# A change to a kernel

A Trainium2 kernel in raw Bass. Each change is traced through the code before it is run; then its result is given, and at the end why.

## The inputs

From the reference program:

~~~python
kernel_name = 'mk_macaron_d2_jaxref_r8_eb6f60'
~~~

The reference program's inputs, by name, type and shape:

~~~text
L0_attn_x: float32 [32, 256, 128]
L0_attn_splat_centers: float32 [16, 16, 8]
L0_attn_splat_deltas: float32 [16, 16, 8]
L0_attn_splat_log_scales: float32 [16, 16]
L0_attn_splat_log_amplitudes: float32 [16, 16]
L0_attn_movement_scale: float32 []
L0_attn_temperature: float32 []
L0_attn_qkv_w: float32 [384, 128]
L0_attn_out_w: float32 [128, 128]
L0_ffn_W1: float32 [128, 32]
L0_ffn_b1: float32 [32]
L0_ffn_W2: float32 [32, 8]
L0_ffn_b2: float32 [8]
L0_ffn_Wa: float32 [8, 128, 512]
L0_ffn_Wb: float32 [8, 512, 128]
L1_attn_W: float32 [128, 384]
L1_attn_b: float32 [384]
L1_ffn_Win: float32 [128, 64]
L1_ffn_bin_: float32 [64]
L1_ffn_W1: float32 [64, 16]
L1_ffn_b1: float32 [64, 16]
L1_ffn_W2: float32 [64, 16]
L1_ffn_b2: float32 [64]
L1_ffn_Wout: float32 [64, 128]
L1_ffn_bout: float32 [128]
~~~

## The kernel

This version passes the check below. Parts that the changes do not touch are left out, as marked.

~~~python
import math
from contextlib import ExitStack
import concourse.bass as bass
from concourse import mybir
F32 = mybir.dt.float32
F16 = mybir.dt.float16
BF16 = mybir.dt.bfloat16
I32 = mybir.dt.int32
U32 = mybir.dt.uint32
ALU = mybir.AluOpType
ACT = mybir.ActivationFunctionType
AX = mybir.AxisListType
P = 128
SAMPLES = 32
TOKENS = 256
TILES = TOKENS // P
EPS = 1e-5
ZONES, ZONE_HIDDEN, TOP_K, ROUTER_H = 8, 512, 3, 32
CHUNKS = ZONE_HIDDEN // P
# ... lines 20 to 23 left out
GROUP = 32
# ... lines 25 to 35 left out
QUARTER = SPLINES // 2
CHUNK_KNOTS = P // QUARTER
MASKED = -9000000000000000.0
# ... lines 39 to 44 stand in the diff
class Chain:
    def __init__(self, engine, semaphore, base=0):
        self.engine, self.semaphore, self.base, self.n = engine, semaphore, base, 0
    def __call__(self, instruction):
        self.n += 1
        instruction.then_inc(self.semaphore, 1)
        self.engine.wait_ge(self.semaphore, self.base + self.n)
def tile_of(x_res, sample, tile=None):
    if isinstance(sample, int):
        rows = x_res[:, TILES * sample:TILES * (sample + 1), :]
    else:
        rows = x_res[:, bass.ds(sample * TILES, TILES), :]
    return rows if tile is None else rows[:, tile, :]
class RowNorm:
    def __init__(self, nc, s, ctx, stage, buffers, depth=2):
        sb, sem = sb_maker(nc, ctx), sem_maker(nc, ctx, stage)
        self.nc, self.s = nc, s
        self.stats = sb(stage + "_stats", [P, TILES, 6], F32)
        self.moments = [sb(f"{stage}_moments{i}", [P, TILES, 2], F32) for i in range(depth)]
        self.shifted = sb(stage + "_shifted", [P, TILES], F32)
        self.rstd = [sb(f"{stage}_rstd{i}", [P, TILES], F32) for i in range(depth)]
        self.out = [sb(f"{stage}_normed{i}", [P, TILES, P], F32) for i in range(buffers)]
        self.stats_ready, self.moments_ready, self.shifted_ready, self.rstd_ready, self.ready = (
            sem(n) for n in ("stats_ready", "moments_ready", "shifted_ready", "rstd_ready", "norm_ready"))
    def statistics(self, dve, b, parity):
# ... lines 70 to 73 left out
        value = b + 1 if isinstance(b, int) else dve.to_reg(b + 1)
# ... lines 75 to 79 left out
    def power(self, pool, b, parity):
        pool.wait_ge(self.moments_ready, b + 1)
        wait(pool, self.rstd_ready, b)
        self.nc.gpsimd.tensor_tensor(self.shifted[:, :], self.moments[parity][:, :, 1], self.s.eps[:, 0:TILES],
                                     ALU.add).then_inc(self.shifted_ready, 1)
        pool.wait_ge(self.shifted_ready, b + 1)
        wait(pool, self.ready, b - 1)
        self.nc.gpsimd.tensor_tensor(self.rstd[parity][:, :], self.shifted[:, :], self.s.minus_half[:, 0:TILES],
                                     ALU.pow).then_inc(self.rstd_ready, 1)
    def powers(self, pool, after=None):
        def power(b, parity):
            self.power(pool, b, parity)
# ... lines 92 to 102 left out
    def apply(self, dve, b, parity, out):
        dve.wait_ge(self.rstd_ready, b + 1)
        for t in range(TILES):
            last = self.nc.vector.tensor_scalar(out[:, t, :], tile_of(self.s.x_res, b, t),
                                                self.moments[parity][:, t, 0:1], self.rstd[parity][:, t:t + 1],
                                                ALU.subtract, ALU.mult)
        last.then_inc(self.ready, 1)
class PairNorm:
    def __init__(self, nc, s, ctx, stage, buffers):
        sb, sem = sb_maker(nc, ctx), sem_maker(nc, ctx, stage)
        self.nc, self.s = nc, s
        self.stats = sb(stage + "_stats", [P, PAIR, 6], F32)
        self.moments = [sb(f"{stage}_moments{i}", [P, PAIR, 2], F32) for i in range(2)]
        self.shifted = sb(stage + "_shifted", [P, PAIR], F32)
        self.rstd = [sb(f"{stage}_rstd{i}", [P, PAIR], F32) for i in range(2)]
        self.out = [sb(f"{stage}_normed{i}", [P, PAIR, P], F32) for i in range(buffers)]
        self.stats_ready, self.moments_ready, self.shifted_ready, self.rstd_ready, self.ready = (
            sem(n) for n in ("stats_ready", "moments_ready", "shifted_ready", "rstd_ready", "norm_ready"))
# ... lines 121 to 125 left out
        value = p + 1 if isinstance(p, int) else dve.to_reg(p + 1)
# ... lines 127 to 131 left out
    def power(self, pool, p, parity):
        pool.wait_ge(self.moments_ready, p + 1)
        wait(pool, self.rstd_ready, p)
        self.nc.gpsimd.tensor_tensor(self.shifted[:, :], self.moments[parity][:, :, 1], self.s.eps[:, :],
                                     ALU.add).then_inc(self.shifted_ready, 1)
        pool.wait_ge(self.shifted_ready, p + 1)
        wait(pool, self.ready, p - 1)
        self.nc.gpsimd.tensor_tensor(self.rstd[parity][:, :], self.shifted[:, :], self.s.minus_half[:, :],
                                     ALU.pow).then_inc(self.rstd_ready, 1)
    def apply(self, dve, p, parity, out):
        dve.wait_ge(self.rstd_ready, p + 1)
        for t in range(PAIR):
            last = self.nc.vector.tensor_scalar(out[:, t, :], pair_of(self.s.x_res, p, t),
                                                self.moments[parity][:, t, 0:1], self.rstd[parity][:, t:t + 1],
                                                ALU.subtract, ALU.mult)
        last.then_inc(self.ready, 1)
def pair_of(x_res, p, tile=None):
    if isinstance(p, int):
        rows = x_res[:, PAIR * p:PAIR * (p + 1), :]
    else:
        rows = x_res[:, bass.ds(p * PAIR, PAIR), :]
# ... lines 153 to 158 left out
def sb_maker(nc, ctx):
    return lambda name, shape, dt: ctx.enter_context(nc.sbuf_tensor(name, shape, dt))
def ps_maker(nc, ctx):
    return lambda name, shape: ctx.enter_context(nc.psum_tensor(name, shape, F32))
SPENT = []
def sem_maker(nc, ctx, stage):
    def make(name):
        SPENT.append(nc.alloc_semaphore(f"{stage}_{name}"))
        return SPENT[-1]
    return make
# ... lines 169 to 172 left out
def load_and_constants(nc, s, a):
    with ExitStack() as ctx:
        sem = sem_maker(nc, ctx, "load")
# ... lines 176 to 200 left out
        for half in range(2):
# ... lines 202 to 217 left out
        with nc.Block() as block:
            @block.sync
            def _(sp):
                for dst, src in loads[:2]:
                    sp.dma_start(dst, src, allow_slow_non_contiguous=True).then_inc(loaded, 16)
                sp.dma_start(s.x_res[:, :, :],
                             a["L0_attn_x"].rearrange("b (t p) d -> p (b t) d", p=P)).then_inc(s.x_loaded, 16)
                for dst, src in loads[2::3]:
                    sp.dma_start(dst, src, allow_slow_non_contiguous=True).then_inc(loaded, 16)
                sp.wait_ge(loaded, 16 * (len(loads) - len(loads[4::3])))
                sp.wait_ge(loaded_by_pool, 16 * len(loads[4::3]))
            @block.scalar
            def _(act):
                for dst, src in loads[3::3]:
                    act.dma_start(dst, src, allow_slow_non_contiguous=True).then_inc(loaded, 16)
            @block.gpsimd
            def _(pool):
# ... lines 235 to 246 left out
            @block.vector
            def _(dve):
# ... lines 249 to 254 stand in the diff
                nc.vector.memset(s.ones16[:, :], 1.0)
                nc.vector.memset(s.zero_cols[:, :], 0.0)
                for quarter in (1, 3):
                    nc.vector.memset(s.spline_b2[quarter * QUARTER:(quarter + 1) * QUARTER, :], 0.0)
def prepare_zones(nc, s):
    with ExitStack() as ctx:
        sb, ps, sem = sb_maker(nc, ctx), ps_maker(nc, ctx), sem_maker(nc, ctx, "zonew")
        row_max = sb("zonew_row_max", [P, 2], F32)
        all_max = sb("zonew_all_max", [1, 2], F32)
        power = sb("zonew_power", [1, 2], F32)
        powers = sb("zonew_powers", [P, 2], F32)
# ... lines 266 to 268 left out
        maxima, turned, power_ready, spread_ready, links = (
            sem(n) for n in ("maxima", "turned", "power_ready", "spread_ready", "links"))
        with nc.Block() as block:
            @block.vector
            def _(dve):
# ... lines 274 to 278 left out
                dve.wait_ge(turned, 1)
# ... lines 280 to 298 left out
            def _(pe):
                pe.wait_ge(maxima, 1)
                for k in range(2):
                    last = nc.tensor.matmul(spread[0:1, k * P:(k + 1) * P], row_max[:, k:k + 1], s.ident32[:, :],
                                            start=True, stop=True)
                last.then_inc(turned, 1)
                pe.wait_ge(power_ready, 1)
                nc.tensor.matmul(spread[:, 0:2], s.ones_row[:, :], power[:, :],
                                 start=True, stop=True).then_inc(spread_ready, 1)
def prepare_splats(nc, s):
    with ExitStack() as ctx:
        sb, ps, sem = sb_maker(nc, ctx), ps_maker(nc, ctx), sem_maker(nc, ctx, "splatw")
# ... lines 311 to 326 left out
        turned = ps("splatw_turned", [P, 4 * P])
        consts = ps("splatw_consts", [P, 2, P])
        (transposed, act_done, temp_ready, links, wide_ready, consts_ready) = (
            sem(n) for n in ("transposed", "act_done", "temp_ready", "links", "wide_ready", "consts_ready"))
# ... lines 331 to 344 left out
            def _(act):
                nc.scalar.activation(scales[:, :], s.log_scales[:, :], ACT.Exp).then_inc(act_done, 1)
                nc.scalar.activation(sig[:, :], s.movement[:, :], ACT.Sigmoid).then_inc(act_done, 1)
                act.wait_ge(temp_ready, 1)
                nc.scalar.activation(log_temp[:, :], temp[:, :], ACT.Ln).then_inc(act_done, 1)
# ... lines 350 to 412 left out
def prepare_splines(nc, s):
    with ExitStack() as ctx:
        sb, ps, sem = sb_maker(nc, ctx), ps_maker(nc, ctx), sem_maker(nc, ctx, "splinew")
        own_spline = sb("splinew_own_spline", [P, QUARTER], F32)
        slot = sb("splinew_slot", [P, QUARTER], F32)
# ... lines 418 to 421 left out
        links, rows_ready, bias_ready = (sem(n) for n in ("links", "rows_ready", "bias_ready"))
        with nc.Block() as block:
            @block.vector
            def _(dve):
# ... lines 426 to 446 left out
            def _(sp):
                sp.wait_ge(s.x_loaded, 16)
            @block.tensor
            def _(pe):
                pe.wait_ge(rows_ready, 1)
                for quarter, kept in enumerate(((), (), (), (1, 3))):
# ... lines 453 to 455 left out
                                         start=(n == 0), stop=(n == len(kept) - 1))
                    if not kept:
# ... lines 458 to 523 stand in the diff
        best = sb(stage + "_best", [SAMPLES, 8], F32)
        best_at = sb(stage + "_best_at", [SAMPLES, 8], U32)
        column = sb(stage + "_column", [SAMPLES, 4], F32)
        zone_number = sb(stage + "_zone_number", [SAMPLES, TOP_K], F32)
# ... lines 528 to 546 stand in the diff
                                 start=False, stop=True).then_inc(logits_ready, 1)
                pe.wait_ge(chosen, 1)
                for k in range(TOP_K):
                    to = slice(k * SAMPLES, (k + 1) * SAMPLES)
                    nc.tensor.matmul(spread[:, to], weights[:, k, :], s.ident32[0:SAMPLES, 0:SAMPLES],
                                     start=True, stop=True)
                    last = nc.tensor.matmul(numbers[:, to], zone_number[:, k:k + 1],
                                            s.ident32[0:SAMPLES, 0:SAMPLES], start=True, stop=True)
# ... lines 555 to 560 stand in the diff
                act.wait_ge(max_ready, 1)
                nc.scalar.activation(probs[:, :], logits[:, :], ACT.Exp, bias=column[:, MAX:MAX + 1],
# ... lines 563 to 568 stand in the diff
                nc.vector.tensor_reduce(column[:, MAX:MAX + 1], logits[:, :], AX.X, ALU.max,
                                        negate=True).then_inc(max_ready, 1)
                dve.wait_ge(exp_ready, 1)
                link(nc.vector.reciprocal(column[:, INVERSE:INVERSE + 1], column[:, SUM:SUM + 1]))
                link(nc.vector.tensor_scalar(probs[:, :], probs[:, :], column[:, INVERSE:INVERSE + 1], None, ALU.mult))
# ... lines 574 to 578 left out
                nc.vector.tensor_scalar(weights[:, :, :], best[:, 0:TOP_K].unsqueeze(2).to_broadcast([SAMPLES, TOP_K, P]),
                                        column[:, INVERSE:INVERSE + 1], None, ALU.mult).then_inc(chosen, 1)
                dve.wait_ge(spread_ready, 1)
# ... lines 582 to 584 left out
                for digit, number, to in ((1, number_row[:, 1, :], SAMPLES), (2, number_row[:, 2, :], SAMPLES),
                                          (TOP_K, number_row[:, 0, 1:SAMPLES], SAMPLES - 1),
                                          (TOP_K + 1, number_row[:, 1, 1:SAMPLES], SAMPLES - 1)):
                    link(nc.vector.scalar_tensor_tensor(code[:, 0:to], number, float(ZONES ** digit), code[:, 0:to],
                                                        ALU.mult, ALU.add))
                nc.vector.tensor_copy(s.zone_code[:, :], code[:, :])
# ... lines 591 to 617 stand in the diff
                    last.then_inc(first, 1)
                def second_product(u, b, k, parity, zone):
                    pe.wait_ge(split, u + 1)
                    if k == 0:
                        wait(pe, added, b - 1)
# ... lines 623 to 631 left out
                def turn_back(b, parity):
                    pe.wait_ge(copied, b + 1)
                    for t in range(TILES):
# ... lines 635 to 683 stand in the diff
                    scale = s.unit_scale[:, bass.ds(b + k * SAMPLES, 1)]
                    nc.vector.tensor_scalar(hid_hi[k][:, :, :], hidden[k][:, :, :], scale, None,
                                            ALU.mult).then_inc(high, 1)
                    dve.wait_ge(high, u + 1)
                    nc.vector.scalar_tensor_tensor(hid_lo[k][:, :, :], hidden[k][:, :, :], scale,
# ... lines 689 to 718 stand in the diff
        linear = sb(stage + "_linear", [P, 2, TOKENS], F32)
        square = sb(stage + "_square", [P, 2, TOKENS], F32)
        queries, keys = ([sb(f"{stage}_{n}{i}", [P, FTILES, TOKENS], F32) for i in range(DEEP)]
# ... lines 722 to 731 left out
        (normt_done, linear_done, values_done, features_half, features_done, fill_done, negmax_turned, logits_done,
         mix_done, parts_turned, mixed_turned, out_done) = (
            sem(n) for n in ("normt_done", "linear_done", "values_done", "features_half", "features_done", "fill_done",
                             "negmax_turned", "logits_done", "mix_done", "parts_turned", "mixed_turned", "out_done"))
        normt_kept, linear_kept, queries_kept, keys_kept, exp_done, parts_kept, mixed_kept = (
            sem(n) for n in ("normt_kept", "linear_kept", "queries_kept", "keys_kept", "exp_done", "parts_kept",
                             "mixed_kept"))
        values_kept, max_done, shifted, shared, added, link_share = (
            sem(n) for n in ("values_kept", "max_done", "shifted", "shared", "added", "link_share"))
        squared, centered_ready = sem("squared"), sem("centered_ready")
        def misc_left(engine, of, user):
            slot, n = of - LEAD[user], ORDER.index(user)
            while True:
                slot, n = slot - (n == 0), (n - 1) % len(ORDER)
                name, of = ORDER[n], slot + LEAD[ORDER[n]]
# ... lines 747 to 750 left out
            semaphore, count = {"values": (values_kept, of + 1), "normed": (normt_kept, of + 1),
                                "linear": (linear_kept, of + 1), "parts1": (shared, 2 * of + 2),
                                "mixed": (mixed_kept, of + 1), "out": (added, of + 1),
                                "shift0": (shifted, 2 * of + 1), "parts0": (shared, 2 * of + 1),
# ... lines 755 to 765 stand in the diff
            return not isinstance(b, int) or 0 <= b + lead < SAMPLES
        def head_rows(g):
            return slice(GROUP * g, GROUP * (g + 1))
        with nc.Block() as block:
            @block.tensor
            def _(pe):
                def turn_norm(b):
                    pe.wait_ge(norm_ready, b + 1)
# ... lines 774 to 997 left out
            def _(dve):
                def statistics(b, at):
                    wait(dve, norm_ready, b - DEEP + 1)
                    norm.statistics(dve, b, at)
# ... lines 1002 to 1019 left out
                def share(b, half):
                    dve.wait_ge(parts_turned, 2 * b + half + 1)
                    link = Chain(dve, link_share, 2 * b + half)
                    parts = misc_ps[:, :].rearrange("p (k n c) -> p k n c", k=TILES, c=GROUP)
# ... lines 1024 to 1028 left out
                def add(b):
                    dve.wait_ge(out_done, b + 1)
                    rows = tile_of(s.x_res, b)
                    nc.vector.tensor_tensor(rows, rows, misc_ps[:, 0:TOKENS].rearrange("p (t d) -> p t d", t=TILES),
                                            ALU.add).then_inc(added, 1)
                def slot(b, at):
                    after = (at + 1) % DEEP
# ... lines 1036 to 1052 left out
                    if one:
                        shift(b + 1, after, 1)
                    if two:
                        maxima(b + 2, (1, 2))
                    if own:
# ... lines 1058 to 1063 stand in the diff
            @block.gpsimd
            def _(pool):
                def apply(b, at):
                    pool.wait_ge(norm.rstd_ready, b + 1)
                    wait(pool, norm_ready, b)
                    nc.gpsimd.tensor_tensor(centered[:, :, :], tile_of(s.x_res, b),
                                            norm.moments[at][:, :, 0:1].to_broadcast([P, TILES, P]),
                                            ALU.subtract).then_inc(centered_ready, 1)
                    pool.wait_ge(centered_ready, b + 1)
                    wait(pool, normt_done, b)
# ... lines 1074 to 1079 stand in the diff
                                            ALU.mult).then_inc(squared, 1)
                def slot(b, at):
                    if there(b, 2):
                        make_squares(b + 2)
# ... lines 1084 to 1089 stand in the diff
    WIDE = 2 * TOKENS
    ROUNDS = (((0, 0), (0, 1), (1, 0), (1, 1)), ((0, 2), (0, 3), (1, 2), (1, 3)))
    with ExitStack() as ctx:
        sb, ps, sem = sb_maker(nc, ctx), ps_maker(nc, ctx), sem_maker(nc, ctx, stage)
        norm = PairNorm(nc, s, ctx, stage, 2)
        normed, norm_ready = norm.out, norm.ready
# ... lines 1096 to 1099 left out
        turned = ps(stage + "_turned", [P, WIDE])
# ... lines 1101 to 1104 left out
        (turned_ready, normt_ready, inner_a_ready, inner_b_ready, inner_b_kept, bent_act, bent_dve, bent_pool,
         summed_ready, summed_kept, result_ready, biased, added, stored) = (
            sem(n) for n in ("turned_ready", "normt_ready", "inner_a_ready", "inner_b_ready", "inner_b_kept",
                             "bent_act", "bent_dve", "bent_pool", "summed_ready", "summed_kept", "result_ready",
                             "biased", "added", "stored"))
        with nc.Block() as block:
            def run(engine, *steps):
                ahead = max(lead for _, lead in steps)
                def turn(p, at):
                    for step, lead in steps:
                        if not isinstance(p, int) or 0 <= p + lead < PAIRS:
                            step(p + lead, (at + lead) % 2)
# ... lines 1117 to 1124 left out
            def _(dve):
                def statistics(p, parity):
                    norm.statistics(dve, p, parity)
                def apply(p, parity):
                    wait(dve, turned_ready, p - 1)
                    norm.apply(dve, p, parity, normed[parity])
# ... lines 1131 to 1141 left out
                def add(p, parity):
                    dve.wait_ge(result_ready, p + 1)
                    dve.wait_ge(biased, p + 1)
                    rows = pair_of(s.x_res, p)
                    nc.vector.tensor_tensor(rows, rows, result[parity][:, :].rearrange("p (t d) -> p t d", t=PAIR),
                                            ALU.add).then_inc(added, 1)
# ... lines 1148 to 1151 left out
                def power(p, parity):
                    norm.power(pool, p, parity)
# ... lines 1154 to 1233 left out
                def _(sp):
                    rows = out.rearrange("b (t p) d -> p (b t) d", p=P)
                    with sp.Fori(0, PAIRS, 1) as p:
                        sp.wait_ge(added, p + 1)
                        sp.dma_start(rows[:, bass.ds(p * PAIR, PAIR), :], pair_of(s.x_res, p)).then_inc(stored, 16)
                    sp.wait_ge(stored, 16 * PAIRS)
def causal_attention(nc, s, stage):
    BLOCKS = ((0, 0), (1, 0), (1, 1))
    V_BUFFERS = 4
    with ExitStack() as ctx:
        sb, ps, sem = sb_maker(nc, ctx), ps_maker(nc, ctx), sem_maker(nc, ctx, stage)
        norm = RowNorm(nc, s, ctx, stage, 2)
        normed, norm_ready = norm.out, norm.ready
# ... lines 1247 to 1262 left out
            sem(n) for n in ("turned", "normt_ready", "qk_done", "v_done", "qk_ready", "v_ready",
                             "scores_done", "max_ready", "exp_done", "probst_done", "probst_ready",
                             "result_done", "added", "link_sum"))
        SPANS = (slice(0, P), slice(P, 3 * P))
        DIAGONAL = (slice(0, P), slice(2 * P, 3 * P))
        with nc.Block() as block:
            def run(engine, *steps):
                ahead = max(lead for _, lead in steps)
                def turn(b, at):
                    for step, lead in steps:
                        if not isinstance(b, int) or 0 <= b + lead < SAMPLES:
                            step(b + lead, (at + lead) % 2, (at + lead) % V_BUFFERS)
# ... lines 1275 to 1283 left out
                def statistics(b, parity, buf):
                    norm.statistics(dve, b, parity)
                def apply(b, parity, buf):
                    wait(dve, turned, b - 1)
                    norm.apply(dve, b, parity, normed[parity])
# ... lines 1289 to 1313 left out
            def _(pool):
                norm.powers(pool)
# ... lines 1316 to 1363 left out
            def _(act):
# ... lines 1365 to 1377 left out
                def scores(b, parity, buf):
                    act.wait_ge(max_ready, b + 1)
                    wait(act, probst_done, b - 1)
                    for t in range(TILES):
                        last = nc.scalar.activation(probs[parity][:, SPANS[t]], scores_ps[parity][:, SPANS[t]], ACT.Exp,
                                                    bias=neg_max[parity][:, t:t + 1],
                                                    accum_out=sums[parity][:, t:t + 1])
                    last.then_inc(exp_done, 1)
                def keep_probs(b, parity, buf):
                    act.wait_ge(probst_done, b + 1)
                    wait(act, result_done, b - 1)
                    nc.scalar.activation(probs_t[parity][:, :], probst_ps[:, 0:3 * P],
                                         ACT.Copy).then_inc(probst_ready, 1)
                run(act, (keep_normed, 4), (keep_probs, 0), (scores, 1), (projections, 3))
def build(nc, a, out):
    with ExitStack() as ctx:
        sb = sb_maker(nc, ctx)
# ... lines 1395 to 1403 stand in the diff
        s.row_index = sb("row_index", [P, 1], I32)
        s.ones_row = sb("ones_row", [1, P], F32)
        s.eps = sb("eps", [P, PAIR], F32)
        s.minus_half = sb("minus_half", [P, PAIR], F32)
        s.wa_hi, s.wa_lo, s.wb_hi, s.wb_lo = (
            sb(name, [P, ZONES * ZONE_HIDDEN], F16) for name in ("wa_hi", "wa_lo", "wb_hi", "wb_lo"))
        s.router_w1 = sb("router_w1", [P, ROUTER_H], F32)
# ... lines 1411 to 1438 left out
        with ExitStack() as setup:
# ... lines 1440 to 1454 left out
            s.bout_row = st("bout_row", [1, P], F32)
            load_and_constants(nc, s, a)
# ... lines 1457 to 1468 stand in the diff
        splines(nc, s, "spline_a")
        causal_attention(nc, s, "causal")
# ... lines 1471 to 1492 left out
~~~

## The check

Each version is built for the chip and then run in the instruction-level simulator with its race detector on. The run must end, and the outputs must be finite and agree with the reference within bounds. A version can fail by a data race, a semaphore race, a deadlock, NaN or inf, wrong values, a read of memory that it has not written, or a refusal by the build. The simulator fills memory that was never written with NaN and refuses most reads of bytes that still belong to an earlier tile.

## Change 1, to the kernel above

~~~diff
--- before.py
+++ after.py
@@ -39,6 +39,13 @@
 def wait(engine, semaphore, value):
     if isinstance(value, int) and value <= 0:
         return
+    engine.wait_ge(semaphore, value)
+def settle(engine, semaphore, value):
+    if isinstance(value, int):
+        wait(engine, semaphore, value)
+        return
+    value = engine.to_reg(value)
+    engine.wait_ge(semaphore, 1)
     engine.wait_ge(semaphore, value)
 def pairs(engine, first, end):
     return engine.Fori(first, end - 1, 2)
@@ -249,6 +256,8 @@
                 nc.vector.memset(s.ones_row[:, :], 1.0)
                 nc.vector.memset(s.eps[:, :], EPS)
                 nc.vector.memset(s.minus_half[:, :], -0.5)
+                nc.vector.memset(s.half[:, :], 0.5)
+                nc.vector.memset(s.minus_ones[:, :], -1.0)
                 nc.vector.memset(s.neg_max[:, :, :, :], 0.0)
                 nc.vector.memset(s.values[:, :, :, :, 0:SUM_COLUMN + 1], 1.0)
                 nc.vector.memset(s.values[:, :, :, :, SUM_COLUMN + 1:GROUP], 0.0)
@@ -458,66 +467,42 @@
                         nc.tensor.matmul(out, s.zero_cols[:, :], s.relu_bias[:, 0, 0:1], start=True, stop=True)
                 nc.tensor.matmul(out_bias[:, :], s.ones_row[:, :], half_row[:, :],
                                  start=True, stop=True).then_inc(bias_ready, 1)
-def zone_norm(nc, s, stage):
+class Moments:
+    def __init__(self, nc, s, ctx, stage, samples):
+        sb, sem = sb_maker(nc, ctx), sem_maker(nc, ctx, stage)
+        self.nc, self.s, self.tiles = nc, s, TILES * samples
+        self.stats = [sb(f"{stage}_zone_stats{i}", [P, self.tiles, 6], F32) for i in range(2)]
+        self.moments = [sb(f"{stage}_zone_moments{i}", [P, self.tiles, 2], F32) for i in range(2)]
+        self.shifted = sb(stage + "_zone_shifted", [P, self.tiles], F32)
+        self.stats_ready, self.moments_ready, self.mean_ready, self.shifted_ready, self.rstd_ready = (
+            sem("zone_" + n) for n in ("stats_ready", "moments_ready", "mean_ready", "shifted_ready", "rstd_ready"))
+    def statistics(self, dve, n):
+        rows = self.s.x_res[:, n * self.tiles:(n + 1) * self.tiles, :]
+        for t in range(self.tiles):
+            last = self.nc.vector.bn_stats(self.stats[n % 2][:, t, :], rows[:, t, :])
+        last.then_inc(self.stats_ready, 1)
+        dve.wait_ge(self.stats_ready, n + 1)
+        wait(dve, self.rstd_ready, n - 1)
+        for t in range(self.tiles):
+            last = self.nc.vector.bn_aggr(self.moments[n % 2][:, t, :], self.stats[n % 2][:, t, :])
+        last.then_inc(self.moments_ready, 1)
+    def power(self, pool, n):
+        nc, s = self.nc, self.s
+        columns = slice(n * self.tiles, (n + 1) * self.tiles)
+        pool.wait_ge(self.moments_ready, n + 1)
+        wait(pool, self.rstd_ready, n)
+        nc.gpsimd.tensor_copy(s.mean[:, columns], self.moments[n % 2][:, :, 0])
+        nc.gpsimd.tensor_tensor(self.shifted[:, :], self.moments[n % 2][:, :, 1],
+                                s.eps[:, 0:1].to_broadcast([P, self.tiles]), ALU.add).then_inc(self.shifted_ready, 1)
+        pool.wait_ge(self.shifted_ready, n + 1)
+        nc.gpsimd.tensor_tensor(s.rstd[:, columns], self.shifted[:, :],
+                                s.minus_half[:, 0:1].to_broadcast([P, self.tiles]),
+                                ALU.pow).then_inc(self.rstd_ready, 1)
+def route(nc, s, stage, few=0):
     with ExitStack() as ctx:
         sb, ps, sem = sb_maker(nc, ctx), ps_maker(nc, ctx), sem_maker(nc, ctx, stage)
-        norm = RowNorm(nc, s, ctx, stage, 2)
-        normed, norm_ready = norm.out, norm.ready
-        turned = [ps(f"{stage}_turned{i}", [P, 512]) for i in range(2)]
-        turned_ready, high_ready, parts_ready = (
-            sem(n) for n in ("turned_ready", "high_ready", "parts_ready"))
-        with nc.Block() as block:
-            @block.vector
-            def _(dve):
-                def apply(b, parity):
-                    wait(dve, turned_ready, b - 1)
-                    norm.apply(dve, b, parity, normed[parity])
-                    dve.wait_ge(norm_ready, b + 1)
-                    rows = tile_of(s.x_res, b)
-                    nc.vector.scalar_tensor_tensor(rows, normed[parity][:, :, :], 0.5, rows, ALU.mult, ALU.add)
-                def low(b, parity):
-                    dve.wait_ge(high_ready, b + 1)
-                    nc.vector.tensor_tensor(s.norm_lo[:, bass.ds(b, 1), :], turned[parity][:, 0:TOKENS],
-                                            s.norm_hi[:, bass.ds(b, 1), :], ALU.subtract).then_inc(parts_ready, 1)
-                norm.statistics(dve, 0, 0)
-                norm.statistics(dve, 1, 1)
-                apply(0, 0)
-                with pairs(dve, 1, SAMPLES - 1) as i:
-                    for step, parity in ((0, 1), (1, 0)):
-                        norm.statistics(dve, i + step + 1, 1 - parity)
-                        apply(i + step, parity)
-                        low(i + step - 1, 1 - parity)
-                apply(SAMPLES - 1, 1)
-                low(SAMPLES - 2, 0)
-                low(SAMPLES - 1, 1)
-            @block.gpsimd
-            def _(pool):
-                norm.powers(pool)
-            @block.tensor
-            def _(pe):
-                def transpose(b, parity):
-                    pe.wait_ge(norm_ready, b + 1)
-                    wait(pe, parts_ready, b - 1)
-                    for t in range(TILES):
-                        last = nc.tensor.transpose(turned[parity][:, t * P:(t + 1) * P],
-                                                   normed[parity][:, t, :], s.ident32[:, :])
-                    last.then_inc(turned_ready, 1)
-                transpose(0, 0)
-                transpose(1, 1)
-                with pairs(pe, 2, SAMPLES) as i:
-                    for parity in range(2):
-                        transpose(i + parity, parity)
-            @block.scalar
-            def _(act):
-                with pairs(act, 0, SAMPLES) as i:
-                    for parity in range(2):
-                        b = i + parity
-                        act.wait_ge(turned_ready, b + 1)
-                        nc.scalar.activation(s.norm_hi[:, bass.ds(b, 1), :], turned[parity][:, 0:TOKENS], ACT.Copy,
-                                             accum_out=s.pooled[:, bass.ds(b, 1)]).then_inc(high_ready, 1)
-def route(nc, s, stage):
-    with ExitStack() as ctx:
-        sb, ps, sem = sb_maker(nc, ctx), ps_maker(nc, ctx), sem_maker(nc, ctx, stage)
+        mean_rstd = sb(stage + "_mean_rstd", [P, SAMPLES * TILES], F32)
+        pooled = sb(stage + "_pooled", [P, 2, SAMPLES], F32)
         hidden = sb(stage + "_hidden", [ROUTER_H, SAMPLES], F32)
         logits = sb(stage + "_logits", [SAMPLES, ZONES], F32)
         probs = sb(stage + "_probs", [SAMPLES, ZONES], F32)
@@ -528,19 +513,44 @@
         weights = sb(stage + "_weights", [SAMPLES, TOP_K, P], F32)
         number_row = sb(stage + "_number_row", [1, TOP_K, SAMPLES], F32)
         code = sb(stage + "_code", [1, SAMPLES], F32)
+        pooled_ps = ps(stage + "_pooled_ps", [P, 2, SAMPLES])
         hidden_ps = ps(stage + "_hidden_ps", [ROUTER_H, SAMPLES])
         logits_ps = ps(stage + "_logits_ps", [SAMPLES, ZONES])
         spread = ps(stage + "_spread", [P, UNITS])
         numbers = ps(stage + "_numbers", [1, UNITS])
-        hidden_in, hidden_ready, logits_ready, max_ready, exp_ready, chosen, spread_ready, links = (
-            sem(n) for n in ("hidden_in", "hidden_ready", "logits_ready", "max_ready", "exp_ready", "chosen",
-                             "spread_ready", "links"))
+        (products_ready, pooled_in, pooled_ready, hidden_in, hidden_ready, logits_ready, max_ready, exp_ready, chosen,
+         spread_ready, links) = (
+            sem(n) for n in ("products_ready", "pooled_in", "pooled_ready", "hidden_in", "hidden_ready", "logits_ready",
+                             "max_ready", "exp_ready", "chosen", "spread_ready", "links"))
+        moments = Moments(nc, s, ctx, stage, few) if few else None
+        parts = SAMPLES // few if few else 1
         MAX, SUM, TOP_SUM, INVERSE = range(4)
         with nc.Block() as block:
+            @block.gpsimd
+            def _(pool):
+                for n in range(parts if few else 0):
+                    moments.power(pool, n)
             @block.tensor
             def _(pe):
-                nc.tensor.matmul(hidden_ps[:, :], s.router_w1[:, :], s.pooled[:, :],
-                                 start=True, stop=True).then_inc(hidden_in, 1)
+                for n in range(parts):
+                    if few:
+                        pe.wait_ge(moments.rstd_ready, n + 1)
+                    for b in range(n * SAMPLES // parts, (n + 1) * SAMPLES // parts):
+                        for t in range(TILES):
+                            row = TILES * b + t
+                            nc.tensor.matmul(pooled_ps[:, 0, b:b + 1], s.x_res[:, row, :], s.rstd[:, row:row + 1],
+                                             start=(t == 0), stop=(t == TILES - 1))
+                pe.wait_ge(products_ready, 1)
+                for t in range(TILES):
+                    last = nc.tensor.matmul(pooled_ps[:, 1, :], s.minus_ones[:, :],
+                                            mean_rstd[:, :].rearrange("p (b t) -> p t b", t=TILES)[:, t, :],
+                                            start=(t == 0), stop=(t == TILES - 1))
+                last.then_inc(pooled_in, 1)
+                pe.wait_ge(pooled_ready, 1)
+                for n in range(2):
+                    last = nc.tensor.matmul(hidden_ps[:, :], s.router_w1[:, :], pooled[:, n, :],
+                                            start=(n == 0), stop=(n == 1))
+                last.then_inc(hidden_in, 1)
                 pe.wait_ge(hidden_ready, 1)
                 nc.tensor.matmul(logits_ps[:, :], hidden[:, :], s.router_w2[:, :], start=True, stop=False)
                 nc.tensor.matmul(logits_ps[:, :], s.ones_row[:, 0:SAMPLES], s.router_b2[:, :],
@@ -555,6 +565,8 @@
                 last.then_inc(spread_ready, 1)
             @block.scalar
             def _(act):
+                act.wait_ge(pooled_in, 1)
+                nc.scalar.activation(pooled[:, :, :], pooled_ps[:, :, :], ACT.Copy).then_inc(pooled_ready, 1)
                 act.wait_ge(hidden_in, 1)
                 nc.scalar.activation(hidden[:, :], hidden_ps[:, :], ACT.Tanh, bias=s.router_b1[:, :],
                                      scale=1.0 / TOKENS).then_inc(hidden_ready, 1)
@@ -563,6 +575,12 @@
                                      accum_out=column[:, SUM:SUM + 1]).then_inc(exp_ready, 1)
             @block.vector
             def _(dve):
+                for n in range(parts if few else 0):
+                    moments.statistics(dve, n)
+                if few:
+                    dve.wait_ge(moments.rstd_ready, parts)
+                nc.vector.tensor_tensor(mean_rstd[:, :], s.mean[:, :], s.rstd[:, :],
+                                        ALU.mult).then_inc(products_ready, 1)
                 link = Chain(dve, links)
                 dve.wait_ge(logits_ready, 1)
                 link(nc.vector.tensor_copy(logits[:, :], logits_ps[:, :]))
@@ -591,27 +609,72 @@
 def zones(nc, s, stage):
     with ExitStack() as ctx:
         sb, ps, sem = sb_maker(nc, ctx), ps_maker(nc, ctx), sem_maker(nc, ctx, stage)
+        centered = sb(stage + "_centered", [P, TILES, P], F32)
+        normed = [sb(f"{stage}_normed{i}", [P, TILES, P], F32) for i in range(2)]
+        half = sb(stage + "_half", [P, TILES, P], F32)
+        norm_hi = [sb(f"{stage}_norm_hi{i}", [P, TOKENS], F16) for i in range(2)]
+        norm_lo = [sb(f"{stage}_norm_lo{i}", [P, TOKENS], F16) for i in range(2)]
         hidden = [sb(f"{stage}_hidden{i}", [P, CHUNKS, TOKENS], F32) for i in range(TOP_K)]
         hid_hi = [sb(f"{stage}_hid_hi{i}", [P, CHUNKS, TOKENS], F16) for i in range(TOP_K)]
         hid_lo = [sb(f"{stage}_hid_lo{i}", [P, CHUNKS, TOKENS], F16) for i in range(TOP_K)]
         result = [sb(f"{stage}_result{i}", [P, TOKENS], F32) for i in range(2)]
-        hidden_ps = [ps(f"{stage}_hidden_ps{i}", [P, CHUNKS, TOKENS]) for i in range(TOP_K)]
+        turned = [ps(f"{stage}_turned{i}", [P, TOKENS]) for i in range(2)]
+        hidden_ps = [ps(f"{stage}_hidden_ps{i}", [P, CHUNKS, TOKENS]) for i in range(2)]
         result_ps = [ps(f"{stage}_result_ps{i}", [P, 2, TOKENS]) for i in range(2)]
+        centered_ready, norm_ready, half_ready, x_ready, norm_turned, norm_high, norm_parts = (
+            sem(n) for n in ("centered_ready", "norm_ready", "half_ready", "x_ready", "norm_turned", "norm_high",
+                             "norm_parts"))
         first, gelu_done, split, high, second, copied, turned_ready, added = (
             sem(n) for n in ("first", "gelu_done", "split", "high", "second", "copied", "turned_ready", "added"))
+        LOOP_END = SAMPLES - 3
         with nc.Block() as block:
+            @block.gpsimd
+            def _(pool):
+                def norm(b, parity):
+                    rows = tile_of(s.x_res, b)
+                    columns = bass.ds(b * TILES, TILES)
+                    settle(pool, norm_ready, b)
+                    nc.gpsimd.tensor_tensor(centered[:, :, :], rows,
+                                            s.mean[:, columns].unsqueeze(2).to_broadcast([P, TILES, P]),
+                                            ALU.subtract).then_inc(centered_ready, 1)
+                    settle(pool, centered_ready, b + 1)
+                    settle(pool, norm_turned, b - 1)
+                    nc.gpsimd.tensor_tensor(normed[parity][:, :, :], centered[:, :, :],
+                                            s.rstd[:, columns].unsqueeze(2).to_broadcast([P, TILES, P]),
+                                            ALU.mult).then_inc(norm_ready, 1)
+                    pool.wait_ge(norm_ready, b + 1)
+                    wait(pool, x_ready, b)
+                    nc.gpsimd.tensor_tensor(half[:, :, :], normed[parity][:, :, :],
+                                            s.half[:, 0:1].unsqueeze(2).to_broadcast([P, TILES, P]),
+                                            ALU.mult).then_inc(half_ready, 1)
+                    settle(pool, half_ready, b + 1)
+                    nc.gpsimd.tensor_tensor(rows, rows, half[:, :, :], ALU.add).then_inc(x_ready, 1)
+                norm(0, 0)
+                norm(1, 1)
+                with pairs(pool, 2, SAMPLES) as i:
+                    for parity in range(2):
+                        norm(i + parity, parity)
             @block.tensor
             def _(pe):
                 def zones_of(b):
                     code = pe.value_load(s.zone_code[0:1, bass.ds(b, 1)], min_val=0,
                                          max_val=ZONES ** (TOP_K + 2) - 1)
                     return [(code // ZONES ** k) % ZONES for k in range(TOP_K + 2)]
-                def first_product(u, b, zone, k):
-                    wait(pe, gelu_done, u - TOP_K + 1)
-                    x_hi, x_lo = s.norm_hi[:, bass.ds(b, 1), :], s.norm_lo[:, bass.ds(b, 1), :]
+                def turn(b, parity):
+                    pe.wait_ge(norm_ready, b + 1)
+                    wait(pe, norm_parts, b - 1)
+                    for t in range(TILES):
+                        last = nc.tensor.transpose(turned[parity][:, t * P:(t + 1) * P], normed[parity][:, t, :],
+                                                   s.ident32[:, :])
+                    last.then_inc(norm_turned, 1)
+                def first_product(u, b, zone, k, of, to):
+                    wait(pe, gelu_done, u - 1)
+                    if k == 0:
+                        pe.wait_ge(norm_parts, b + 1)
+                    x_hi, x_lo = norm_hi[of][:, :], norm_lo[of][:, :]
                     for c in range(CHUNKS):
                         at = bass.ds(zone * ZONE_HIDDEN + c * P, P)
-                        out = hidden_ps[k][:, c, :]
+                        out = hidden_ps[to][:, c, :]
                         nc.tensor.matmul(out, s.wa_hi[:, at], x_hi, start=True, stop=False)
                         nc.tensor.matmul(out, s.wa_hi[:, at], x_lo, start=False, stop=False)
                         last = nc.tensor.matmul(out, s.wa_lo[:, at], x_hi, start=False, stop=True)
@@ -635,49 +698,69 @@
                         last = nc.tensor.transpose(result_ps[parity][:, 1, t * P:(t + 1) * P],
                                                    result[parity][:, t * P:(t + 1) * P], s.ident32[:, :])
                     last.then_inc(turned_ready, 1)
-                def sample(b, parity, is_first=False, is_last=False):
+                def sample(b, parity, is_first=False, is_last=False, turns=True):
                     chosen = zones_of(b)
                     for k in range(TOP_K):
                         u = TOP_K * b + k
                         if not (is_last and k > 0):
-                            first_product(u + 2, b if k == 0 else b + 1, chosen[k + 2], (k + 2) % TOP_K)
+                            first_product(u + 2, b if k == 0 else b + 1, chosen[k + 2], (k + 2) % TOP_K,
+                                          parity if k == 0 else 1 - parity, (parity + k) % 2)
                         second_product(u, b, k, parity, chosen[k])
+                        if k == 0 and turns:
+                            turn(b + 2, parity)
                         if k == 1 and not is_first:
                             turn_back(b - 1, 1 - parity)
                 start_zones = zones_of(0)
+                turn(0, 0)
+                turn(1, 1)
                 for k in range(2):
-                    first_product(k, 0, start_zones[k], k)
+                    first_product(k, 0, start_zones[k], k, 0, k)
                 sample(0, 0, is_first=True)
-                with pairs(pe, 1, SAMPLES - 1) as i:
+                with pairs(pe, 1, LOOP_END) as i:
                     sample(i, 1)
                     sample(i + 1, 0)
-                sample(SAMPLES - 1, 1, is_last=True)
+                sample(SAMPLES - 3, 1)
+                sample(SAMPLES - 2, 0, turns=False)
+                sample(SAMPLES - 1, 1, is_last=True, turns=False)
                 turn_back(SAMPLES - 1, 1)
             @block.scalar
             def _(act):
-                def gelu(u, k):
+                def keep_high(b, parity):
+                    act.wait_ge(norm_turned, b + 1)
+                    nc.scalar.activation(norm_hi[parity][:, :], turned[parity][:, :], ACT.Copy).then_inc(norm_high, 1)
+                def gelu(u, k, of):
                     act.wait_ge(first, u + 1)
                     wait(act, split, u - TOP_K + 1)
-                    nc.scalar.activation(hidden[k][:, :, :], hidden_ps[k][:, :, :], ACT.Gelu_apprx_tanh,
+                    nc.scalar.activation(hidden[k][:, :, :], hidden_ps[of][:, :, :], ACT.Gelu_apprx_tanh,
                                          scale=s.gelu_scale[:, :]).then_inc(gelu_done, 1)
                 def copy_result(b, parity):
                     act.wait_ge(second, TOP_K * (b + 1))
                     wait(act, turned_ready, b - 1)
                     nc.scalar.activation(result[parity][:, :], result_ps[parity][:, 0, :], ACT.Copy,
                                          scale=s.zone_out_scale[:, :]).then_inc(copied, 1)
-                def sample(b, parity, is_first=False):
+                def sample(b, parity, is_first=False, turns=True):
                     for k in range(TOP_K):
-                        gelu(TOP_K * b + k, k)
+                        gelu(TOP_K * b + k, k, (parity + k) % 2)
                         if k == 1 and not is_first:
                             copy_result(b - 1, 1 - parity)
+                    if turns:
+                        keep_high(b + 2, parity)
+                keep_high(0, 0)
+                keep_high(1, 1)
                 sample(0, 0, is_first=True)
                 sample(1, 1)
-                with pairs(act, 2, SAMPLES) as i:
+                with pairs(act, 2, SAMPLES - 2) as i:
                     sample(i, 0)
                     sample(i + 1, 1)
+                sample(SAMPLES - 2, 0, turns=False)
+                sample(SAMPLES - 1, 1, turns=False)
                 copy_result(SAMPLES - 1, 1)
             @block.vector
             def _(dve):
+                def keep_low(b, parity):
+                    dve.wait_ge(norm_high, b + 1)
+                    nc.vector.tensor_tensor(norm_lo[parity][:, :], turned[parity][:, :], norm_hi[parity][:, :],
+                                            ALU.subtract).then_inc(norm_parts, 1)
                 def split_unit(u, b, k):
                     dve.wait_ge(gelu_done, u + 1)
                     wait(dve, second, u - TOP_K + 1)
@@ -689,30 +772,38 @@
                                                    hid_hi[k][:, :, :], ALU.mult, ALU.subtract).then_inc(split, 1)
                 def add(b, parity):
                     dve.wait_ge(turned_ready, b + 1)
+                    dve.wait_ge(x_ready, b + 1)
                     rows = tile_of(s.x_res, b)
                     nc.vector.tensor_tensor(rows, rows,
                                             result_ps[parity][:, 1, :].rearrange("p (t d) -> p t d", t=TILES),
                                             ALU.add).then_inc(added, 1)
-                def sample(b, parity, is_first=False):
+                def sample(b, parity, is_first=False, turns=True):
                     for k in range(TOP_K):
                         split_unit(TOP_K * b + k, b, k)
-                        if k == 2 and not is_first:
-                            add(b - 1, 1 - parity)
+                    if turns:
+                        keep_low(b + 2, parity)
+                    if not is_first:
+                        add(b - 1, 1 - parity)
+                keep_low(0, 0)
+                keep_low(1, 1)
                 sample(0, 0, is_first=True)
-                with pairs(dve, 1, SAMPLES - 1) as i:
+                with pairs(dve, 1, LOOP_END) as i:
                     sample(i, 1)
                     sample(i + 1, 0)
-                sample(SAMPLES - 1, 1)
+                sample(SAMPLES - 3, 1)
+                sample(SAMPLES - 2, 0, turns=False)
+                sample(SAMPLES - 1, 1, turns=False)
                 add(SAMPLES - 1, 1)
 def splat_attention(nc, s, stage):
     DEEP = 3
     MISC = (("linear", 2), ("out", -2), ("values", 1), ("parts1", -1), ("mixed", -1), ("shift0", 1), ("shift1", 1),
             ("parts0", 0), ("normed", 3))
-    FIRST, LAST = -4, 2
+    FIRST, LOOP, LAST = -4, 5, 2
     LEAD, ORDER = dict(MISC), [name for name, _ in MISC]
     with ExitStack() as ctx:
         sb, ps, sem = sb_maker(nc, ctx), ps_maker(nc, ctx), sem_maker(nc, ctx, stage)
         norm = RowNorm(nc, s, ctx, stage, 1, DEEP)
+        ended = RowNorm(nc, s, ctx, stage + "_ended", 0, DEEP)
         normed, norm_ready = norm.out[0], norm.ready
         centered = sb(stage + "_centered", [P, TILES, P], F32)
         normed_t = [sb(f"{stage}_normed_t{i}", [P, TOKENS], F32) for i in range(DEEP)]
@@ -755,11 +846,11 @@
                                 "shift1": (shifted, 2 * of + 2)}[name]
             engine.wait_ge(semaphore, count)
         def run(engine, slot):
-            for b in range(FIRST, LAST):
+            for b in range(FIRST, LOOP):
                 slot(b, b % DEEP)
-            with engine.Fori(LAST, SAMPLES - 6 - (DEEP - 1), DEEP) as i:
+            with engine.Fori(LOOP, SAMPLES - 6 - (DEEP - 1), DEEP) as i:
                 for n in range(DEEP):
-                    slot(i + n, (LAST + n) % DEEP)
+                    slot(i + n, (LOOP + n) % DEEP)
             for b in range(SAMPLES - 6, SAMPLES + LAST):
                 slot(b, b % DEEP)
         def there(b, lead):
@@ -1058,6 +1149,9 @@
                         share(b, 0)
                     if there(b, 4):
                         statistics(b + 4, after)
+                    if there(b, -2):
+                        settle(dve, added, b - 1)
+                        ended.statistics(dve, b - 2, after)
                     if two:
                         maxima(b + 2, (3,))
                 run(dve, slot)
@@ -1074,6 +1168,11 @@
                     nc.gpsimd.tensor_tensor(normed[:, :, :], centered[:, :, :],
                                             norm.rstd[at][:, :].unsqueeze(2).to_broadcast([P, TILES, P]),
                                             ALU.mult).then_inc(norm_ready, 1)
+                def keep_moments(b, at):
+                    columns = slice(TILES * b, TILES * (b + 1)) if isinstance(b, int) else bass.ds(b * TILES, TILES)
+                    settle(pool, ended.rstd_ready, b + 1)
+                    nc.gpsimd.tensor_copy(s.mean[:, columns], ended.moments[at][:, :, 0])
+                    nc.gpsimd.tensor_copy(s.rstd[:, columns], ended.rstd[at][:, :]).then_inc(ended.ready, 1)
                 def make_squares(b):
                     pool.wait_ge(linear_kept, b + 1)
                     nc.gpsimd.tensor_tensor(square[:, :, :], linear[:, :, :], linear[:, :, :],
@@ -1084,6 +1183,9 @@
                     if there(b, 3):
                         norm.power(pool, b + 3, at)
                         apply(b + 3, at)
+                    if there(b, -2):
+                        ended.power(pool, b - 2, (at + 1) % DEEP)
+                        keep_moments(b - 2, (at + 1) % DEEP)
                 run(pool, slot)
 def splines(nc, s, stage, out=None):
     PAIRS = SAMPLES // 2
@@ -1395,9 +1497,10 @@
         s = Store()
         s.x_loaded = ctx.enter_context(nc.semaphore("x_loaded"))
         s.x_res = sb("x_res", [P, SAMPLES * TILES, P], F32)
-        s.norm_hi = sb("norm_hi", [P, SAMPLES, TOKENS], F16)
-        s.norm_lo = sb("norm_lo", [P, SAMPLES, TOKENS], F16)
-        s.pooled = sb("pooled", [P, SAMPLES], F32)
+        s.mean = sb("mean", [P, SAMPLES * TILES], F32)
+        s.rstd = sb("rstd", [P, SAMPLES * TILES], F32)
+        s.half = sb("half", [P, 1], F32)
+        s.minus_ones = sb("minus_ones", [P, P], F32)
         s.ident32 = sb("ident32", [P, P], F32)
         s.ident16 = sb("ident16", [P, P], F16)
         s.causal = sb("causal", [P, P], BF16)
@@ -1457,12 +1560,10 @@
             prepare_zones(nc, s)
             prepare_splats(nc, s)
             prepare_splines(nc, s)
-        zone_norm(nc, s, "norm_a")
-        route(nc, s, "route_a")
+        route(nc, s, "route_a", few=8)
         zones(nc, s, "zones_a")
         recycle(nc)
         splat_attention(nc, s, "splat")
-        zone_norm(nc, s, "norm_b")
         route(nc, s, "route_b")
         zones(nc, s, "zones_b")
         recycle(nc)
~~~

### Trace

1. The diff in order.
- `settle` is new: with a register value it waits for 1, then for the value.
- Load: memsets of `s.half`, `s.minus_ones`.
- `zone_norm` goes; `Moments` comes (16 tiles per part when `few=8`).
- `route`: a Pool block, `pooled_ps`, `mean_rstd`, `pooled`, and three semaphores.
- `zones`: Pool normalises; `turned` is two `[P, TOKENS]` PSUM tensors, `hidden_ps` goes from 3 to 2, with `norm_hi`/`norm_lo` pairs and seven semaphores. PE, ACT and DVE loops are re-cut.
- `splat_attention`: a second `RowNorm`, `ended`, depth 3, and `keep_moments` on Pool; the loop starts at 5.
- `build`: `s.mean` and `s.rstd` replace `norm_hi`, `norm_lo`, `pooled`.

2. Space. `norm_hi` and `norm_lo` free 2 × 16 KiB per partition. Zones adds 1 + 2 + 1 + 1 + 1 KiB. SBUF shrinks. PSUM in zones: `hidden_ps` 2 × 4 KiB, `result_ps` 2 × 2 KiB, `turned` 2 × 1 KiB: 14 KiB packed, 16 KiB bank-padded. Both fit 16 KiB exactly or better.

3. `Moments`, n = 0..3. `bn_aggr(n)` waits `rstd_ready` n-1, so at n=2 it waits 1, meaning `power(0)` finished both reads of `moments[0]`. `power` waits `rstd_ready` n before rewriting `shifted`. The `s.mean` copy has no increment, but the later `pow` has. Each Q7 core takes its instructions in order and an instruction completes when all eight have signalled (the Trainium skill, GPSIMD Engine Reference), so `rstd_ready` 4 covers the copy. DVE waits `parts` before `mean_rstd`. Closed.

4. Route arithmetic. Row `2b+t` of `x_res` times the rstd column sums x·rstd over tokens; `minus_ones` times mean·rstd subtracts the second sum. Both are added in `hidden_ps` over n=0,1. Could a `start=True` clear an open group? The groups on `pooled_ps` follow one another, each t=0 then t=1, so none is open. ACT copies after `pooled_in`; PE waits `pooled_ready`. The values agree with the old pooled sum. In `route_b`, `few=0` and `s.rstd`, `s.mean` come from splat. Closed.

5. Zones, Pool. b=0: centered, wait 1, normed, wait `norm_ready` 1, half, wait `half_ready` 1, add to rows, `x_ready` 1. b=2: `norm_ready` 2, `norm_turned` 1, so `normed[0]` is free of `turn(0)`; the earlier half read is closed by `half_ready`. DVE `add` waits `x_ready` b+1. All operands are SBUF, which Pool needs. Closed.

6. Hidden buffers. Unit v=3b+k+2 goes to `(parity + k) % 2`, equal to v%2; `gelu` reads `(parity + k) % 2` for u=3b+k, equal to u%2. `first_product` waits `gelu_done` v-1, so unit v-2 has been read. For b=0: units 0,1 go to 0,1, then unit 2 to 0 after one gelu. Closed.

7. `norm_hi[parity]` rewritten by `keep_high(b+2)`: it follows `gelu(3b+2)`, which waits `first` 3b+3, so all three first products of sample b are done. `norm_lo` follows `norm_high`. `turn(b+2)` waits `norm_parts` b+1. Closed.

8. Trip counts. PE and DVE: 0, loop 1..28, then 29, 30, 31; turns reach 31 at b=29. ACT: 0, 1, loop 2..29, 30, 31. Cycle check: `keep_high(b+2)` needs `turn(b+2)`, which comes after `second_product(3b)`, which needs `split` 3b+1, already issued earlier on DVE, and `added` b-1. `add(b-2)` ends DVE sample b-1 and needs `turn_back(b-2)` in PE sample b-1. No cycle.

9. Do `turned[0]` and `turned[1]` share a bank? Each is 1 KiB, where the removed code used `[P, 512]`. In steady state `turn(b+2)` follows `split(3b)`, issued on DVE after `keep_low(b+1)`, so the other half is idle. At the start, `turn(1)` waits only `norm_ready` 2 and nothing orders it after `keep_high(0)` or `keep_low(0)`. If raw PSUM allocation packs, a PE write and a reader meet in one bank × quadrant, which the Trainium skill's PSUM page calls a collision. Whether allocation pads is not printed. Open.

10. Splat loop: slots -4..4, Fori from 5 in threes through 25, then 26..33. 5%3 = 2 matches `(LOOP + n) % DEEP`. The `ended` index `(at+1)%3` equals (b-2)%3. RAW: `settle(dve, added, b - 1)` covers `add(b-2)`; Pool waits `moments_ready`, then `rstd_ready`. `ended.ready` is incremented by `keep_moments`, and `ended.power` waits it at b-1. Closed.

11. WAR on `ended.moments[i]`. `ended.statistics(dve, b - 2, after)` rewrites what Pool's `keep_moments(b-5)` reads in Pool slot b-3. What holds DVE back? In a middle slot, say b=10, `statistics(b + 4, after)` first waits `norm_ready` 14-2=12, so `apply(11)` in Pool slot 8 is done, which follows `keep_moments(5)` in slot 7. Ordered.

12. The tail. `there(b, 4)` ends at b=27. Slot 28 rewrites `moments[2]`, last read by `keep_moments(23)`; the preceding `maxima(30)` should need features of sample 30 and so `make_squares(30)`, at the head of Pool slot 28: ordered. Slots 29 to 31 rest on `make_squares(31)` at the head of Pool slot 29, which proves Pool slot 28 (`keep_moments(26)`) done. Slot 32: `ended.statistics(30)` writes `moments[0]`, read by `keep_moments(27)` in Pool slot 29, after the squares. No later Pool result feeds PE, ACT or DVE: the last squares and the last `norm_ready` are earlier, and `settle` on `added` waits only for DVE's own add. Slot 33 has the same gap for `moments[1]` against `keep_moments(28)`. Only a wait inside `RowNorm.statistics` could close this; those lines are left out. The main norm's caller adds its own `wait(dve, norm_ready, b - DEEP + 1)`, which suggests the method does not guard moments itself.

13. Weighing. Arithmetic, counts, space and cycles close. Two places remain: the start of zones (the half-bank `turned` pair, met first if allocation packs) and the unguarded reuse of `ended.moments` in slots 32 and 33. Both would appear as unordered accesses, and both depend on unseen parts. A data race is the likeliest failure; a pass is close behind.

Verdict before the run: it fails with a data race (chance of passing: 46 in 100).

### Result

The version failed with a data race.

~~~text
RaceCondition: Single-core race (core 0)
WRITE(splat_ended_moments0) without proper synchronization with prior op READ(splat_ended_moments0) which is Pool instruction #462, but this WRITE is only synchronized with Pool instructions through #461.
Prior Instruction I-8035 :  PL TensorTensor wait:S[splat_ended_rstd_ready]>=27 out=[dt.float32@splat_ended_shifted_set:[[2, 128], [1, 2]]] in=[dt.float32@splat_ended_moments0_set+1:[[4, 128], [2, 2]], dt.float32@eps_set:[[4, 128], [1, 2]]] op=AluOpType.add  update:S[splat_ended_shifted_ready]++1
Current Instruction I-7674 : DVE BNStatsAggregate wait:S[splat_ended_stats_ready]>=31 out=[dt.float32@splat_ended_moments0_set:[[4, 128], [1, 2]]] in=[dt.float32@splat_ended_stats_set:[[12, 128], [1, 6]]] 
~~~

## Trying a fix

Step 12 found this fault: DVE slot 32's `ended.statistics` of sample 30 (`splat_ended_stats_ready` 31) rewrites `splat_ended_moments0` with Pool #462, `ended.power` of sample 27 (`splat_ended_rstd_ready` 27), unordered. A repair needs `ended.ready` at b - 4, counting `keep_moments(b - 5)`; slot 33 has the same gap.

~~~diff
--- before.py
+++ after.py
@@ -1152,4 +1152,6 @@
                     if there(b, -2):
                         settle(dve, added, b - 1)
+                        if not there(b, 4):
+                            wait(dve, ended.ready, b - 4)
                         ended.statistics(dve, b - 2, after)
                     if two:
~~~

Slots 28 to 33 wait for 24 to 29, so both copies and the power of the old sample precede the rewrite. Earlier slots keep the order from `norm_ready`. Pool reaches `keep_moments(b - 5)` in its slot b - 3, needing only moments from DVE slot b - 3, so no cycle appears. No space or loop register is added. The remaining risk is a later fault in `route_b`, `zones_b` or the values, hidden until now. Chance of passing: 84 in 100.

The patched version passed the check.

The run confirms that the added order removes the report with the outputs in bounds; it was not on a chip. The patch cures the fault and keeps the change: in slots 32 and 33 DVE now waits for Pool's last reads of the old moments. In slots 28 to 31 step 12 finds that order already there, partly from left-out lines, so the wait there is likely redundant. Slot 33's wait was not tested alone. The forecast's "needing only moments from DVE slot b - 3" is false: Pool slot 25 also runs `make_squares(27)` and `apply(28)`, which wait for `linear_kept` and `normt_done`.

## Why change 1 failed

The deciding rule is the message's: a rewrite must be synchronized with the earlier read. Before the change there was no second norm; for `norm`, the caller's `wait(dve, norm_ready, b - DEEP + 1)` holds DVE back. The Trainium skill's architecture page calls unsynchronized access by independent engines a real hazard, so a late Pool could read index 30's moments on a chip; not run.

The trace in hindsight. Step 12 decided it: it names slot 32, `moments[0]` and the squares at the head of Pool slot 29. It cites `keep_moments(27)`; the message names the earlier read in `power(27)`, same slot and buffer.

False words in step 12: "Only a wait inside `RowNorm.statistics` could close this". A wait in the slot before the call closes it too, as the patched version does.

Steps 12 and 13 rested on left-out lines of `statistics` and on a guess at what `maxima(30)` needs. The message settles that no wait there covers slot 32. Slot 33 is likely the same gap.

Step 9's doubt about the `turned` pair drew no report, and the patched version keeps those lines; neither version was run on a chip.

To carry over. When a helper's statistics are reused without its apply step, check who orders the rewrite of each rotating buffer after the other engine's last read. Check the tail slots above all, where the main pipeline's waits have run out.
